# A change to a kernel

A Trainium2 kernel in Tile for eight cores. Each change is traced through the code before it is run; then its result is given, and at the end why.

## The reference

~~~python
import numpy as np
import jax
import jax.numpy as jnp
def _softmax(x, axis=-1):
    return jax.nn.softmax(x, axis=axis)
def _gelu(x):
    return jax.nn.gelu(x, approximate=True)
def _silu(x):
    return jax.nn.silu(x)
def _sigmoid(x):
    return jax.nn.sigmoid(x)
def _layernorm(x, axis=-1, eps=1e-05):
    m = jnp.mean(x, axis=axis, keepdims=True)
    v = jnp.var(x, axis=axis, keepdims=True)
    return (x - m) / jnp.sqrt(v + eps)
def _scatter_add(tgt, idx, src, axis=0):
    return tgt.at[idx].add(src)
def _segment_sum(src, seg, n):
    return jax.ops.segment_sum(src, seg, n)
kernel_name = 'mk_xattn_seq_d1_seqx_r2_51e4e8'
def setup_float32(seed: int=0):
    np.random.seed(seed)
    _w = jnp.asarray
    def _rec_inputs():
        import jax
        import jax.numpy as jnp
        _rk = jax.random.key(0)
        x = -0.0001548 + 1 * jax.random.normal(jax.random.fold_in(_rk, 1), (4, 2048, 640), jnp.float32)
        _lenS = 2048 - jax.random.randint(jax.random.fold_in(_rk, 7), (4,), 0, max(1, 2048 // 4) + 1, jnp.int32)
        _lenS2 = 154 - jax.random.randint(jax.random.fold_in(_rk, 8), (4,), 0, max(1, 154 // 4) + 1, jnp.int32)
        _ctx_768P = jax.random.normal(jax.random.fold_in(_rk, 11), (4, 16, 384), jnp.float32)
        _ctx_768c = jax.random.dirichlet(jax.random.fold_in(_rk, 511), 0.3 * jnp.ones((16,), jnp.float32), (4, 154))
        _ctx_768t = jnp.einsum('bsk,bkd->bsd', _ctx_768c, _ctx_768P)
        _ctx_768t = _ctx_768t * jax.lax.rsqrt(jnp.mean(jnp.square(_ctx_768t)) + 1e-12) * 0.953939
        ctx_768 = 0.00141353 + 0.998943 * (_ctx_768t + 0.3 * jax.random.normal(jax.random.fold_in(_rk, 611), (4, 154, 384), jnp.float32))
        return (x, ctx_768)
    x, ctx_768 = _rec_inputs()
    def _L0_xattn_setup():
        import jax, jax.numpy as jnp
        import numpy as np
        HEADS = 8
        NUM_TOKENS = 4
        CROSS_ATTENTION_DIM = 384
        def _mha(q, k, v, heads=HEADS):
            B, Sq, H = q.shape
            Sk = k.shape[1]
            d = H // heads
            qh = q.reshape(B, Sq, heads, d).transpose(0, 2, 1, 3)
            kh = k.reshape(B, Sk, heads, d).transpose(0, 2, 1, 3)
            vh = v.reshape(B, Sk, heads, d).transpose(0, 2, 1, 3)
            scores = jnp.einsum('bhqd,bhkd->bhqk', qh, kh) * jnp.asarray(d, q.dtype) ** (-0.5)
            probs = jax.nn.softmax(scores, axis=-1)
            out = jnp.einsum('bhqk,bhkd->bhqd', probs, vh)
            return out.transpose(0, 2, 1, 3).reshape(B, Sq, H)
        key = jax.random.key(0)
        ks = jax.random.split(key, 10)
        B, S, H, CAD, T = (4, 512, 640, CROSS_ATTENTION_DIM, NUM_TOKENS)
        sc = 0.02
        return {'hidden_states': jax.random.normal(ks[0], (B, S, H), jnp.float32), 'encoder_hidden_states': jax.random.normal(ks[1], (B, 77 + T, CAD), jnp.float32), 'Wq': jax.random.normal(ks[2], (H, H), jnp.float32) * sc, 'Wk': jax.random.normal(ks[3], (CAD, H), jnp.float32) * sc, 'Wv': jax.random.normal(ks[4], (CAD, H), jnp.float32) * sc, 'Wq_ca': jax.random.normal(ks[5], (T, H), jnp.float32) * sc, 'Wk_ca': jax.random.normal(ks[6], (CAD, H), jnp.float32) * sc, 'Wv_ca': jax.random.normal(ks[7], (CAD, H), jnp.float32) * sc, 'Wout': jax.random.normal(ks[8], (H, H), jnp.float32) * sc, 'b_out': jnp.zeros((H,), jnp.float32)}
    _L0_xattn_all = _L0_xattn_setup()
    _L0_xattn_in = {k: v for k, v in _L0_xattn_all.items() if k in ('Wq', 'Wk', 'Wv', 'Wq_ca', 'Wk_ca', 'Wv_ca', 'Wout', 'b_out')}
    del _L0_xattn_all
    return {'x': x, 'ctx_768': ctx_768, 'L0_xattn_Wq': _L0_xattn_in['Wq'], 'L0_xattn_Wk': _L0_xattn_in['Wk'], 'L0_xattn_Wv': _L0_xattn_in['Wv'], 'L0_xattn_Wq_ca': _L0_xattn_in['Wq_ca'], 'L0_xattn_Wk_ca': _L0_xattn_in['Wk_ca'], 'L0_xattn_Wv_ca': _L0_xattn_in['Wv_ca'], 'L0_xattn_Wout': _L0_xattn_in['Wout'], 'L0_xattn_b_out': _L0_xattn_in['b_out']}
def reference_float32(x, ctx_768, L0_xattn_Wq, L0_xattn_Wk, L0_xattn_Wv, L0_xattn_Wq_ca, L0_xattn_Wk_ca, L0_xattn_Wv_ca, L0_xattn_Wout, L0_xattn_b_out):
    import jax
    import jax.numpy as jnp
    def _L0_xattn_ref(hidden_states, encoder_hidden_states, Wq, Wk, Wv, Wq_ca, Wk_ca, Wv_ca, Wout, b_out):
        import jax, jax.numpy as jnp
        import numpy as np
        HEADS = 8
        NUM_TOKENS = 4
        CROSS_ATTENTION_DIM = 384
        def _mha(q, k, v, heads=HEADS):
            B, Sq, H = q.shape
            Sk = k.shape[1]
            d = H // heads
            qh = q.reshape(B, Sq, heads, d).transpose(0, 2, 1, 3)
            kh = k.reshape(B, Sk, heads, d).transpose(0, 2, 1, 3)
            vh = v.reshape(B, Sk, heads, d).transpose(0, 2, 1, 3)
            scores = jnp.einsum('bhqd,bhkd->bhqk', qh, kh) * jnp.asarray(d, q.dtype) ** (-0.5)
            probs = jax.nn.softmax(scores, axis=-1)
            out = jnp.einsum('bhqk,bhkd->bhqd', probs, vh)
            return out.transpose(0, 2, 1, 3).reshape(B, Sq, H)
        residual = hidden_states
        unet_size = residual.shape[1]
        end_pos = encoder_hidden_states.shape[1] - NUM_TOKENS
        enc = encoder_hidden_states[:, :end_pos, :]
        ca = encoder_hidden_states[:, end_pos:, :]
        query = hidden_states @ Wq
        keyt = enc @ Wk
        valt = enc @ Wv
        hs = _mha(query, keyt, valt)
        ca_q1 = jnp.einsum('btc,th->bch', ca, Wq_ca)
        indices = np.linspace(0, CROSS_ATTENTION_DIM - 1, unet_size).astype(np.int64)
        ca_q1 = ca_q1[:, indices, :]
        ca_hs1 = _mha(ca_q1, residual, residual)
        ca_q2 = ca_hs1 @ Wq
        ca_k2 = ca @ Wk_ca
        ca_v2 = ca @ Wv_ca
        ca_hs2 = _mha(ca_q2, ca_k2, ca_v2)
        out = hs + ca_hs2
        out = out @ Wout + b_out
        out = out + residual
        return out
    x = _L0_xattn_ref(x, ctx_768, L0_xattn_Wq, L0_xattn_Wk, L0_xattn_Wv, L0_xattn_Wq_ca, L0_xattn_Wk_ca, L0_xattn_Wv_ca, L0_xattn_Wout, L0_xattn_b_out)
    return x
_drawn_inputs = setup_float32
def setup_float32(seed=0):
    import zlib
    import numpy as np
    out = dict(_drawn_inputs(seed))
    spreads = {'L0_xattn_b_out': (0.0, 0.1)}
    factors = {'L0_xattn_Wq': 8.0, 'L0_xattn_Wk': 8.0, 'L0_xattn_Wq_ca': 8.0, 'L0_xattn_Wk_ca': 8.0}
    for name, (base, spread) in spreads.items():
        noise = np.random.default_rng([zlib.crc32(name.encode()), seed]).standard_normal(out[name].shape)
        drawn = base * np.exp(spread * noise) if base else spread * noise
        out[name] = jnp.asarray(drawn.astype(out[name].dtype))
    for name, factor in factors.items():
        out[name] = (out[name] * factor).astype(out[name].dtype)
    return out
def setup_inputs():
    return {k: jnp.asarray(v).astype(jnp.bfloat16) for k, v in setup_float32(0).items()}
def reference(**inputs):
    out = reference_float32(**{k: v.astype(jnp.float32) for k, v in inputs.items()})
    return jax.tree.map(lambda v: v.astype(jnp.bfloat16), out)
~~~

## The kernel

This version passes the check below.

~~~python
import ml_dtypes
import numpy as np
from concourse import mybir, bass
from concourse.libnrt import PhysicalAddress, get_dma_mask_from_physical, logical_to_physical_core_id
BATCH = ("core_a", "core_b")
F32 = mybir.dt.float32
BF = mybir.dt.bfloat16
ALU = mybir.AluOpType
AX = mybir.AxisListType
ACTF = mybir.ActivationFunctionType
H, NH, D, SK, CAD, S = 640, 8, 80, 150, 384, 2048
SC = float(1.0 / np.sqrt(80.0))
CQ = 193
PAIRS = [(j, h) for j in range(5) for h in range(NH) if max(128 * j, D * h) < min(128 * j + 128, D * h + D)]
JH = [[h for (jj, h) in PAIRS if jj == j] for j in range(5)]
JOFF = [PAIRS.index((j, JH[j][0])) for j in range(5)]
def input_shard_spec():
    return {"x": (BATCH, None, None), "ctx_768": (BATCH, None, None)}
def _consts():
    p = np.arange(128)
    m = np.zeros((128, 5, 8), np.float32)
    for j in range(5):
        for h in range(8):
            v = 128 * j + p - D * h
            m[:, j, h] = (v >= 0) & (v < D)
    mask2 = np.stack([((p // 4) % 8) == h for h in range(8)], 1).astype(np.float32)
    sel = np.zeros((128, 128), np.float32)
    for t in range(4):
        sel[t] = (p % 4) == t
    cb = np.concatenate([np.eye(128, dtype=np.float32), sel, m.reshape(128, 40), mask2], 1).astype(ml_dtypes.bfloat16)
    idx = np.linspace(0, CAD - 1, S).astype(np.int64)
    e = np.zeros((2, 98, 1024), np.float32)
    for half in range(2):
        for t in range(1024):
            w = t // 512
            c = idx[1024 * half + t] - 191 * half - 95 * w
            e[half, c, t] = 1.0
    return cb, e.astype(ml_dtypes.bfloat16)
def kernel(tc, ins, outs):
    nc = tc.nc
    out = outs[0]
    x, ctx = ins["x"], ins["ctx_768"]
    W = {k: ins["L0_xattn_" + k][:] if k == "b_out" else ins["L0_xattn_" + k][:, :] for k in ("Wq", "Wk", "Wv", "Wq_ca", "Wk_ca", "Wv_ca", "Wout", "b_out")}
    cb, e = _consts()
    grp = np.repeat(np.eye(32, dtype=np.float32), 4, axis=0)
    id_d = nc.inline_tensor(np.concatenate([np.eye(128, dtype=np.float32), grp], 1), name="const_i")
    cb_d = nc.inline_tensor(cb, name="const_b")
    e_d = nc.inline_tensor(e, name="const_e")
    pid = nc.sync.partition_id()
    half = nc.sync.snap(pid % 2)
    big = tc.sbuf_pool(name="big", bufs=1)
    work = tc.sbuf_pool(name="work", bufs=2)
    psA = tc.psum_pool(name="psA", bufs=2)
    psB = tc.psum_pool(name="psB", bufs=3)
    psU = tc.psum_pool(name="psU", bufs=1)
    with big as bp, work as wp, psA as pa, psB as pb, psU as pu:
        T = lambda shape, dt, name: bp.tile(shape, dt, name=name)
        NT = 8
        y = [T([128, H], BF, f"y{i}") for i in range(NT)]
        EN = mybir.EngineType
        early = tc.sbuf_pool(name="early", bufs=1)
        ep = early.__enter__()
        T2 = lambda shape, dt, name: ep.tile(shape, dt, name=name)
        ctx1 = T2([128, CAD], BF, "ctx1")
        ctx2 = T2([26, CAD], BF, "ctx2")
        can = T2([4, CAD], BF, "can")
        wqca = T2([4, H], BF, "wqca")
        cbt = T([128, cb.shape[1]], BF, "cbt")
        et = T([98, 1024], BF, "et")
        xT = T2([128, 5, 1024], BF, "xT")
        wq = T2([128, 5, H], BF, "wq")
        wqT = T2([128, 5, H], BF, "wqT")
        wk = T2([128, 3, H], BF, "wk")
        wv = T2([128, 3, H], BF, "wv")
        wkca = T2([128, 3, H], BF, "wkca")
        wvca = T2([128, 3, H], BF, "wvca")
        wo = T([128, 5, H], BF, "wo")
        xb = T([128, NT, H], BF, "xb")
        bb = T([128, H], BF, "bb")
        wz = T2([128, 512], BF, "wz")
        def wload(eng, t, w):
            eng.dma_start(out=t[:], in_=w.rearrange("(k p) f -> p k f", p=128))
        tok0 = [half * 1024, half * 1024 + 512]
        def xtload(g):
            nc.sync.dma_start_transpose(out=xT[:, :, 512 * g:512 * g + 512], in_=x[0, bass.ds(tok0[g], 512), :])
        manual = tc.manual_schedule(engines={EN.PE, EN.Activation, EN.DVE, EN.Pool, EN.SP})
        manual.__enter__()
        idf_t = T([128, 160], F32, "idf")
        idf = idf_t[:, 0:128]
        nc.scalar.dma_start(out=cbt[:], in_=cb_d[:, :])
        nc.scalar.dma_start(out=wqca[:], in_=W["Wq_ca"])
        nc.scalar.dma_start(out=can[:], in_=ctx[0, 150:154, :])
        xtload(0)
        nc.scalar.dma_start(out=ctx1[:], in_=ctx[0, 0:128, :])
        nc.scalar.dma_start(out=ctx2[:], in_=ctx[0, 128:154, :])
        wload(nc.scalar, wq, W["Wq"])
        halfv = nc.vector.snap(nc.vector.partition_id() % 2)
        xtload(1)
        nc.sync.dma_start_transpose(out=wqT[:], in_=W["Wq"])
        nc.sync.dma_start(out=et[:], in_=e_d[bass.ds(half, 1), :, :].squeeze(0))
        nc.sync.dma_start(out=idf_t[:], in_=id_d[:, :])
        mask1 = cbt[:, 256:296].rearrange("p (j h) -> p j h", h=8)
        mask2 = cbt[:, 296:304]
        idb = cbt[:, 0:128]
        sel = cbt[0:4, 128:256]
        bank = lambda dt=F32, nm="pb": pb.tile([128, 512 if dt == F32 else 1024], dt, name="pb")
        nc.vector.memset(wz[:], 0.0)
        dummy = wp.tile([128, 1], F32, name="dummy")
        nc.scalar.activation(dummy[:], wz[:, 0:1], ACTF.Exp)
        encT = T2([128, 3, 288], BF, "encT")
        caT = T2([128, 3, 160], BF, "caT")
        xbt = T2([128, 16, 8, 32], BF, "xbt")
        vz = T([128, 10, 160], BF, "vz")
        pp = [T([128, 8, 160], BF, f"pp{i}") for i in range(2)]
        nc.gpsimd.memset(encT[:, :, 144:160], 0.0)
        nc.gpsimd.memset(caT[:], 0.0)
        nc.gpsimd.memset(xbt[:, 0:8], 0.0)
        nc.gpsimd.memset(xbt[:, 0:8, :, 24:25], 1.0)
        nc.gpsimd.memset(vz[:], 0.0)
        for t in pp:
            nc.gpsimd.memset(t[:, :, 150:160], 0.0)
        ps = bank()
        for i in range(5):
            nc.tensor.matmul(ps[:], wz[:, 0:128], wz[:], start=True, stop=True)
        ps = bank(BF)
        for j in range(5):
            nc.tensor.transpose(ps[:, 4 * j:4 * j + 4], wqca[:, 128 * j:128 * j + 128], idb[0:4, 0:4])
        wbd = T2([128, 5, 8, 4], BF, "wbd")
        nc.vector.tensor_tensor(
            wbd[:], ps[:, 0:20].rearrange("p (j t) -> p j t", t=4).unsqueeze(2).to_broadcast([128, 5, 8, 4]),
            mask1.unsqueeze(3).to_broadcast([128, 5, 8, 4]), ALU.mult)
        ps = bank()
        nc.tensor.matmul(ps[:, 0:CAD], sel, can[:], start=True, stop=True)
        psca = ps
        cabd = T2([128, 8, CQ], BF, "cabd")
        def cabuild(h0, h1):
            nc.vector.tensor_tensor(
                cabd[:, h0:h1], psca[:, bass.ds(halfv * 191, CQ)].unsqueeze(1).to_broadcast([128, h1 - h0, CQ]),
                mask2[:, h0:h1].unsqueeze(2).to_broadcast([128, h1 - h0, CQ]), ALU.mult)
        cabd2 = cabd[:].rearrange("p h c -> p (h c)")
        mu = T([128, 1], F32, "mu")
        fence = T([128, 2], BF, "fence")
        kp = T([128, 4, 128], BF, "kp")
        kraw = T2([128, 2, 128], F32, "kraw")
        kfar = T2([128, 2, 128], F32, "kfar")
        qT = T([128, 5, 1024], BF, "qT")
        pca = {}
        def enctr():
            ps = bank(BF)
            ps3 = ps[:, 0:480].rearrange("p (k c) -> p k c", c=160)
            for k in range(3):
                nc.tensor.transpose(ps3[:, k, 0:128], ctx1[:, 128 * k:128 * k + 128], idb)
                nc.tensor.transpose(ps3[:, k, 128:154], ctx2[:, 128 * k:128 * k + 128], idb[0:26, 0:26])
            nc.vector.tensor_copy(encT[:, :, 0:150], ps3[:, :, 0:150])
            nc.vector.tensor_copy(caT[:, :, 150:154], ps3[:, :, 150:154])
            nc.vector.tensor_copy(encT[:, :, 160:288], encT[:, :, 0:128])
        def kprime(g):
            ps = bank()
            for k in range(5):
                for q in range(4):
                    nc.tensor.matmul(ps[32 * q:32 * q + 32, 0:128], wbd[:, k].rearrange("p h t -> p (h t)"),
                                     xT[:, k, 512 * g + 128 * q:512 * g + 128 * q + 128],
                                     start=(k == 0), stop=(k == 4), skip_group_check=True)
            if g == 0:
                for k in range(5):
                    for q in range(4):
                        nc.tensor.matmul(ps[32 * q:32 * q + 32, 128:129], wbd[:, k].rearrange("p h t -> p (h t)"),
                                         xT[:, k, 0:1], start=False, stop=(k == 4), skip_group_check=True)
                nc.vector.tensor_scalar(kp[:, g, :], ps[:, 0:128], ps[:, 128:129], SC, op0=ALU.subtract, op1=ALU.mult)
                nc.vector.tensor_copy(mu[:], ps[:, 128:129])
            else:
                nc.vector.tensor_scalar(kp[:, g, :], ps[:, 0:128], mu[:], SC, op0=ALU.subtract, op1=ALU.mult)
            nc.vector.tensor_copy(kraw[:, g, :], ps[:, 0:128])
        def kprime_far():
            nc.vector.tensor_scalar(kp[:, 2:4, :], kfar[:], mu[:], SC, op0=ALU.subtract, op1=ALU.mult)
        def quad(g, hp):
            if hp == 0:
                pca[g] = ep.tile([128, 4, 8 * CQ], BF, name="pca", bufs=3)
            t = pca[g]
            ss = [pa.tile([128, 2, 512], F32, name="s") for _ in range(2)]
            for q in range(4):
                nc.tensor.matmul(ss[q // 2][:, q % 2, 0:2 * CQ], kp[32 * q:32 * q + 32, g, :],
                                 cabd2[32 * q:32 * q + 32, 2 * CQ * hp:2 * CQ * hp + 2 * CQ], start=True, stop=True)
            for a in range(2):
                nc.scalar.activation(t[:, 2 * a:2 * a + 2, 2 * CQ * hp:2 * CQ * hp + 2 * CQ], ss[a][:, :, 0:2 * CQ], ACTF.Exp)
        def qproj(g, m, eng=None):
            ps = bank()
            for k in range(5):
                nc.tensor.matmul(ps[:], wq[:, k, 128 * m:128 * m + 128], xT[:, k, 512 * g:512 * g + 512],
                                 start=(k == 0), stop=(k == 4))
            if eng is None:
                nc.vector.tensor_copy(qT[:, m, 512 * g:512 * g + 512], ps[:])
            else:
                nc.scalar.copy(qT[:, m, 512 * g:512 * g + 512], ps[:])
        u = pu.tile([128, 512], F32, name="u")
        def xbproj(g):
            for a in range(2):
                ps = bank()
                p4 = ps[:].rearrange("p (t h x) -> p t h x", t=2, h=8)
                for t in range(2):
                    kt = 4 * g + 2 * a + t
                    for j in range(5):
                        n = len(JH[j])
                        nc.tensor.matmul(p4[:, t, JH[j][0]:JH[j][0] + n, 0:24], xT[:, j, 128 * kt:128 * kt + 128],
                                         bbk[:, JOFF[j]:JOFF[j] + n, :],
                                         start=(t == 0 and j == 0), stop=(j == 4), skip_group_check=True)
                nc.vector.tensor_copy(xbt[:, 4 * g + 2 * a:4 * g + 2 * a + 2, :, 0:24], p4[:, :, :, 0:24])
        def capv(g):
            for q in range(4):
                kt = 4 * g + q
                for h in range(8):
                    r = 32 * (h % 4)
                    nc.tensor.matmul(u[r:r + 32, CQ * (h // 4):CQ * (h // 4) + CQ], xbt[:, kt, h, :],
                                     pca[g][:, q, CQ * h:CQ * h + CQ],
                                     start=(kt == 0 and h < 4), stop=(kt == 15), skip_group_check=True)
        qd = tc.dram_tile([H, 1024], BF, name="qd")
        kd = tc.dram_tile([H, SK], BF, name="kd")
        qh = T([80, 8, 1024], BF, "qh")
        kh = T([80, 8, SK], BF, "kh")
        kT = T2([128, 5, SK], BF, "kT")
        def qmap(g):
            tk = slice(512 * g, 512 * g + 512)
            nc.sync.dma_start(out=qd[:, tk].rearrange("(j p) t -> p j t", p=128), in_=qT[:, :, tk])
            nc.sync.dma_start(out=qh[:, :, tk], in_=qd[:, tk].rearrange("(h d) t -> d h t", d=80))
        def kmap():
            nc.sync.dma_start(out=kd[:, :].rearrange("(j p) t -> p j t", p=128), in_=kT[:])
            nc.sync.dma_start(out=kh[:], in_=kd[:, :].rearrange("(h d) t -> d h t", d=80))
        def kproj(j0, j1):
            ps = bank()
            for j in range(j0, j1):
                for k in range(3):
                    nc.tensor.matmul(ps[:, SK * (j - j0):SK * (j - j0) + SK], wk[:, k, 128 * j:128 * j + 128], encT[:, k, 0:SK],
                                     start=(j == j0 and k == 0), stop=(k == 2), skip_group_check=True)
            nc.vector.tensor_scalar_mul(kT[:, j0:j1, :].rearrange("p j c -> p (j c)"), ps[:, 0:SK * (j1 - j0)], SC)
        k2 = T([128, 5, 4], F32, "k2")
        k2d = T([128, 5, 3], F32, "k2d")
        k2b = T([128, 5, 8, 3], BF, "k2b")
        bbk = T([128, 12, 24], BF, "bbk")
        def k2proj():
            ps = bank()
            pk = ps[:, 0:20].rearrange("p (j t) -> p j t", t=4)
            for j in range(5):
                for k in range(3):
                    nc.tensor.matmul(pk[:, j, :], wkca[:, k, 128 * j:128 * j + 128], caT[:, k, 150:154],
                                     start=(j == 0 and k == 0), stop=(k == 2), skip_group_check=True)
            nc.vector.tensor_scalar_mul(k2[:], pk, SC)
            nc.vector.tensor_tensor(k2d[:], k2[:, :, 0:3], k2[:, :, 3:4].to_broadcast([128, 5, 3]), ALU.subtract)
            nc.vector.tensor_tensor(k2b[:], k2d[:].unsqueeze(2).to_broadcast([128, 5, 8, 3]),
                                    mask1.unsqueeze(3).to_broadcast([128, 5, 8, 3]), ALU.mult)
        def bproj():
            ps = bank()
            pbm = ps[:, 0:120].rearrange("p (j x) -> p j x", x=24)
            for jo in range(5):
                for j in range(5):
                    nc.tensor.matmul(pbm[:, jo, :], wqT[:, j, 128 * jo:128 * jo + 128], k2b[:, j].rearrange("p h t -> p (h t)"),
                                     start=(jo == 0 and j == 0), stop=(j == 4), skip_group_check=True)
            for j in range(5):
                n = len(JH[j])
                nc.vector.tensor_tensor(
                    bbk[:, JOFF[j]:JOFF[j] + n, :], pbm[:, j, :].unsqueeze(1).to_broadcast([128, n, 24]),
                    mask1[:, j, JH[j][0]:JH[j][0] + n].unsqueeze(2).to_broadcast([128, n, 24]), ALU.mult)
        VC = [sorted({(128 * c) // 160, (128 * c + 127) // 160}) for c in range(10)]
        def vproj(cs, eng):
            ps = bank()
            off, cps = 0, []
            for c in cs:
                n = 80 * len(VC[c])
                st = (128 * c) % 160
                h0 = VC[c][0]
                for k in range(3):
                    nc.tensor.matmul(ps[:, off:off + n], encT[:, k, st:st + 128], wv[:, k, 80 * h0:80 * h0 + n],
                                     start=(c == cs[0] and k == 0), stop=(k == 2), skip_group_check=True)
                split = 160 - st if st else 128
                for i, h in enumerate(VC[c]):
                    lo, hi = (0, min(split, 128)) if i == 0 else (split, 128)
                    r = lo
                    while r < hi:
                        step = min(hi - r, {0: 128, 32: 32, 64: 64, 96: 32}[r])
                        cps.append((r, step, c, 80 * i, off + 80 * i))
                        r += step
                off += n
            for r, step, c, o, po in cps:
                if eng == "act":
                    nc.scalar.copy(vz[r:r + step, c, o:o + 80], ps[r:r + step, po:po + 80])
                else:
                    nc.vector.tensor_copy(vz[r:r + step, c, o:o + 80], ps[r:r + step, po:po + 80])
        v2 = T([128, 2, 4, 80], BF, "v2")
        def v2proj():
            for a in range(2):
                ps = bank()
                for k in range(3):
                    nc.tensor.matmul(ps[:, 0:320], caT[:, k, 26:154], wvca[:, k, 320 * a:320 * a + 320], start=(k == 0), stop=(k == 2))
                nc.vector.tensor_copy(v2[96:128, a].rearrange("p h d -> p (h d)"), ps[96:128, 0:320])
        def v2place():
            for h in range(4):
                c, r = divmod(160 * h + 150, 128)
                nc.sync.dma_start(out=vz[r:r + 4, c::5, 0:80], in_=v2[124:128, :, h, :])
        def warm(n):
            ps = bank()
            for i in range(n):
                nc.tensor.matmul(ps[:], wz[:, 0:128], wz[:], start=True, stop=True)
        p2e = T([128, NT, 8, 4], F32, "p2e")
        s4 = T([98, 2, 8, 4], F32, "s4")
        nc.vector.memset(s4[:], 0.0)
        def expand():
            ps = bank()
            for i in range(NT):
                nc.tensor.matmul(ps[:, 32 * i:32 * i + 32], et[:, 128 * i:128 * i + 128], p2[:, i // 4, :],
                                 start=(i == 0), stop=True, skip_group_check=True)
            nc.vector.tensor_copy(p2e[:].rearrange("p i h t -> p (i h t)"), ps[:, 0:256])
        st = {}
        def score(i, a, now=True):
            tk = slice(128 * i, 128 * i + 128)
            if a == 0:
                st[i] = dict(nm=wp.tile([128, 8], F32, name="nm"), l=wp.tile([128, 8], F32, name="l"), rl=wp.tile([128, 8], F32, name="rl"),
                             PT=wp.tile([128, 10, 128], BF, name="PT"), O=wp.tile([128, 8, 80], BF, name="O"), OT=wp.tile([128, 5, 128], BF, name="OT"))
            nm, l = st[i]["nm"], st[i]["l"]
            s = pa.tile([128, 2, 512], F32, name="s")
            for k in range(4):
                nc.tensor.matmul(s[:, k // 2, SK * (k % 2):SK * (k % 2) + SK], qh[:, 4 * a + k, tk], kh[:, 4 * a + k, :],
                                 start=(k % 2 == 0), stop=(k % 2 == 1), skip_group_check=True)
            st[i][a] = s
            if now:
                rowmax(i, a)
        def rowmax(i, a):
            nc.vector.tensor_reduce(st[i]["nm"][:, 4 * a:4 * a + 4], st[i][a][:, :, 0:300].rearrange("p b (h k) -> p b h k", k=SK),
                                    AX.X, ALU.max, negate=True)
        def expo(i, a):
            P, nm, l, s = pp[i % 2], st[i]["nm"], st[i]["l"], st[i][a]
            for k in range(4):
                h = 4 * a + k
                nc.scalar.activation(P[:, h, 0:SK], s[:, k // 2, SK * (k % 2):SK * (k % 2) + SK], ACTF.Exp,
                                     bias=nm[:, h:h + 1], accum_out=l[:, h:h + 1])
        def pca_(i, a):
            P, l = pp[i % 2], st[i]["l"]
            hs = slice(4 * a, 4 * a + 4)
            nc.gpsimd.tensor_tensor(P[:, hs, 150:154], p2e[:, i, hs, :], l[:, hs].unsqueeze(2).to_broadcast([128, 4, 4]), ALU.mult)
        def xbadd(i):
            nc.gpsimd.tensor_tensor(xb[:, i, :], xb[:, i, :], bb[:], ALU.add)
        def ptr(i, a):
            PT = st[i]["PT"]
            Pf = pp[i % 2][:].rearrange("p h k -> p (h k)")
            ps = bank(BF)
            for c in range(5):
                cc_ = 5 * a + c
                nc.tensor.transpose(ps[:, 128 * c:128 * c + 128], Pf[:, 128 * cc_:128 * cc_ + 128], idb)
            if a:
                nc.vector.tensor_copy(PT[:, 5:10, :].rearrange("p c t -> p (c t)"), ps[:, 0:640])
            else:
                nc.scalar.copy(PT[:, 0:5, :].rearrange("p c t -> p (c t)"), ps[:, 0:640])
        def pv(i, a):
            PT, O, rl, l = st[i]["PT"], st[i]["O"], st[i]["rl"], st[i]["l"]
            ps = bank()
            for c in range(5 * a, 5 * a + 5):
                n = 80 * len(VC[c])
                o = 80 * (VC[c][0] - 4 * a)
                nc.tensor.matmul(ps[:, o:o + n], PT[:, c, :], vz[:, c, 0:n], start=(c == 5 * a), stop=(c == 5 * a + 4), skip_group_check=True)
            if a == 0:
                nc.vector.reciprocal(rl[:], l[:])
            nc.vector.tensor_tensor(O[:, 4 * a:4 * a + 4, :], ps[:, 0:320].rearrange("p (h d) -> p h d", d=80),
                                    rl[:, 4 * a:4 * a + 4].unsqueeze(2).to_broadcast([128, 4, 80]), ALU.mult)
        def otr(i):
            O, OT = st[i]["O"], st[i]["OT"]
            Of = O[:].rearrange("p h d -> p (h d)")
            ps = bank(BF)
            for j in range(5):
                nc.tensor.transpose(ps[:, 128 * j:128 * j + 128], Of[:, 128 * j:128 * j + 128], idb)
            nc.vector.tensor_copy(OT[:, 0:3, :].rearrange("p c t -> p (c t)"), ps[:, 0:384])
            nc.scalar.copy(OT[:, 3:5, :].rearrange("p c t -> p (c t)"), ps[:, 384:640])
        def wout(i, a):
            OT = st[i]["OT"]
            ps = pu.tile([128, 512], F32, name="u") if a else bank()
            for j in range(5):
                nc.tensor.matmul(ps[:, 0:320], OT[:, j, :], wo[:, j, 320 * a:320 * a + 320], start=(j == 0), stop=(j == 4))
            nc.vector.tensor_tensor(y[i][:, 320 * a:320 * a + 320], ps[:, 0:320], xb[:, i, 320 * a:320 * a + 320], ALU.add)
        LIMIT = 60.0
        camax = T2([128, 1], F32, "camax")
        kmax = T2([128, 1], F32, "kmax")
        okf = T2([1, 2], F32, "okf")
        oki = T2([1, 1], mybir.dt.int32, "oki")
        def guard():
            nc.vector.tensor_reduce(kmax[:], kp[:].rearrange("p g k -> p (g k)"), AX.X, ALU.max, apply_absolute_value=True)
            nc.vector.tensor_tensor(kmax[:], kmax[:], camax[:], ALU.mult)
        def guard2():
            ps = bank()
            nc.tensor.matmul(ps[0:1, 0:32], kmax[:], idf_t[:, 128:160], start=True, stop=True)
            nc.vector.tensor_reduce(okf[:, 0:1], ps[0:1, 0:32], AX.X, ALU.max)
            nc.vector.tensor_scalar(oki[:], okf[:, 0:1], LIMIT, None, op0=ALU.is_le)
        mx4 = T2([98, 4], F32, "mx4")
        mx1 = T2([98, 1], F32, "mx1")
        nmB = T2([98, 2, 128], BF, "nmB")
        pex = T2([128, CQ], BF, "pex")
        cah = T2([128, CQ], BF, "cah")
        kpg = T2([128, 128], BF, "kpg")
        xbh = T2([128, 4, 32], BF, "xbh")
        def exact(tp):
            tph = tp[0:98, :].rearrange("p (w h x) -> p w h x", w=2, h=8)
            with tc.For_i(0, 8) as h:
                nc.vector.tensor_copy(cah[:], cabd[:, bass.ds(h, 1), :].squeeze(1))
                for w in range(2):
                    for q in range(4):
                        ps = bank()
                        nc.tensor.matmul(ps[0:98, :], cah[32 * q:32 * q + 32, 95 * w:95 * w + 98],
                                         kp[32 * q:32 * q + 32].rearrange("p g k -> p (g k)"), start=True, stop=True)
                        nc.vector.tensor_reduce(mx4[:, q:q + 1], ps[0:98, :], AX.X, ALU.max)
                    nc.vector.tensor_reduce(mx1[:], mx4[:], AX.X, ALU.max, negate=True)
                    nc.vector.tensor_copy(nmB[:, w, :], mx1[:].to_broadcast([98, 128]))
                acc = bank()
                nc.tensor.matmul(acc[0:98, 0:64], wz[:, 0:98], wz[:, 0:64], start=True, stop=False, skip_group_check=True)
                with tc.For_i(0, 4) as g:
                    nc.vector.tensor_copy(kpg[:], kp[:, bass.ds(g, 1), :].squeeze(1))
                    nc.vector.tensor_copy(xbh[:], xbt[:, bass.ds(g * 4, 4), bass.ds(h, 1), :].squeeze(2))
                    for q in range(4):
                        ps = bank()
                        nc.tensor.matmul(ps[:, 0:CQ], kpg[32 * q:32 * q + 32, :], cah[32 * q:32 * q + 32, :],
                                         start=True, stop=False, skip_group_check=True)
                        nc.tensor.matmul(ps[:, 0:98], nmB[:, 0, :], idb[0:98, 0:98], start=False, stop=False, skip_group_check=True)
                        nc.tensor.matmul(ps[:, 98:CQ], nmB[:, 1, :], idb[0:98, 3:98], start=False, stop=True, skip_group_check=True)
                        nc.scalar.activation(pex[:], ps[:, 0:CQ], ACTF.Exp)
                        for w in range(2):
                            nc.tensor.matmul(acc[0:98, 32 * w:32 * w + 32], pex[:, 95 * w:95 * w + 98], xbh[:, q, :],
                                             start=False, stop=False, skip_group_check=True)
                nc.vector.tensor_copy(tph[:, :, bass.ds(h, 1), :].squeeze(2), acc[0:98, 0:64].rearrange("p (w x) -> p w x", w=2))
        cabuild(0, 2)
        warm(2)
        kprime(0)
        warm(1)
        quad(0, 0)
        cabuild(2, 4)
        cabuild(4, 6)
        cabuild(6, 8)
        nc.vector.tensor_reduce(camax[:], psca[:, 0:CAD], AX.X, ALU.max, apply_absolute_value=True)
        enctr()
        warm(2)
        quad(0, 1)
        wload(nc.scalar, wkca, W["Wk_ca"])
        qproj(0, 0)
        quad(0, 2)
        wload(nc.scalar, wk, W["Wk"])
        qproj(0, 1)
        quad(0, 3)
        kprime(1)
        wload(nc.scalar, wvca, W["Wv_ca"])
        nc.gpsimd.tensor_copy(fence[:, 0:1], xT[:, 4, 1023:1024])
        nc.gpsimd.tensor_copy(fence[:, 1:2], wqT[:, 4, 639:640])
        with tc.collective(replica_groups=[list(range(8))], shared_outs=[kfar[:], xbt[:, 8:16]], sems=2, stream="swap") as cx:
            def swap(dst, src, sem):
                for arm in tc.SwitchCoreId([EN.Pool], n=512):
                    rank = arm.logical % 8
                    tgt = logical_to_physical_core_id(arm.logical - rank + (rank ^ 1), arm.node_id_4, trn_type="TRN2")
                    pa_ = PhysicalAddress.from_phys(tgt)
                    cx.remote_dma(dst, src, remote_sem=sem, pid=pa_.pnc, routing_id=pa_.rid,
                                  dma_engine_mask=get_dma_mask_from_physical(arm.pa.phys, tgt))
                cx.wait_inc(sem, 16, acquire=[dst])
            swap(kfar[:], kraw[:], cx.sems[0])
            qproj(0, 2)
            quad(1, 0)
            wload(nc.scalar, wv, W["Wv"])
            qproj(0, 3)
            quad(1, 1)
            qproj(0, 4)
            qmap(0)
            quad(1, 2)
            k2proj()
            kproj(0, 3)
            quad(1, 3)
            kprime_far()
            bproj()
            kproj(3, 5)
            kmap()
            nc.sync.dma_start(out=xb[:], in_=x[0, bass.ds(half * 1024, 1024), :].rearrange("(t p) f -> p t f", p=128))
            nc.sync.dma_start(out=bb[:], in_=W["b_out"].partition_broadcast(128))
            wload(nc.sync, wo, W["Wout"])
            quad(2, 0)
            xbproj(0)
            vproj((3, 4), "dve")
            quad(2, 1)
            xbproj(1)
            swap(xbt[:, 8:16], xbt[:, 0:8], cx.sems[1])
            guard()
            vproj((8, 9), "dve")
            quad(2, 2)
            v2proj()
            quad(2, 3)
            capv(0)
            vproj((0, 1, 2), "dve")
            quad(3, 0)
            guard2()
            capv(1)
            vproj((5, 6, 7), "dve")
            v2place()
            quad(3, 1)
            qproj(1, 0)
            ok = nc.values_load(oki[:], engines=[EN.PE, EN.Activation, EN.DVE, EN.Pool, EN.SP], skip_runtime_bounds_check_because="0/1 flag, only compared")
            quad(3, 2)
            qproj(1, 1)
            xbadd(0)
            xbadd(1)
            quad(3, 3)
            capv(2)
        score(0, 0)
        capv(3)
        us = T2([128, 2 * CQ], F32, "us")
        rl2 = T([98, 2, 8], F32, "rl2")
        prod = T2([98, 2, 8, 24], F32, "prod")
        m2 = T([98, 2, 8], F32, "m2")
        e4 = T([98, 2, 8, 4], F32, "e4")
        l2 = T([98, 2, 8], F32, "l2")
        p2 = T([98, 2, 32], BF, "p2")
        nc.vector.tensor_copy(us[:], u[:, 0:2 * CQ])
        expo(0, 0)
        score(0, 1)
        tp = pu.tile([128, 512], F32, name="u")
        for a in range(2):
            for w in range(2):
                nc.tensor.transpose(tp[0:98, 256 * w + 128 * a:256 * w + 128 * a + 128], us[:, CQ * a + 95 * w:CQ * a + 95 * w + 98], idf)
        with tc.If(ok >= 1, preferred_fallthrough_block=False) as safe:
            pass
        with safe.Else():
            exact(tp)
        tv = tp[0:98, :].rearrange("p (w h x) -> p w h x", w=2, h=8)
        nc.vector.reciprocal(rl2[:], tv[:, :, :, 24])
        nc.vector.tensor_tensor(prod[:], tv[:, :, :, 0:24], rl2[:].unsqueeze(3).to_broadcast([98, 2, 8, 24]), ALU.mult)
        nc.vector.tensor_reduce(s4[:, :, :, 0:3], prod[:].rearrange("p w h (y t) -> p w y t h", t=3), AX.X, ALU.add)
        nc.vector.tensor_reduce(m2[:], s4[:], AX.X, ALU.max)
        nc.vector.tensor_tensor(e4[:], s4[:], m2[:].unsqueeze(3).to_broadcast([98, 2, 8, 4]), ALU.subtract)
        expo(0, 1)
        nc.scalar.activation(e4[:], e4[:], ACTF.Exp)
        qproj(1, 2, "act")
        score(1, 0, False)
        score(1, 1, False)
        nc.vector.tensor_reduce(l2[:], e4[:], AX.X, ALU.add)
        nc.vector.reciprocal(l2[:], l2[:])
        nc.vector.tensor_tensor(p2[:].rearrange("p w (h t) -> p w h t", t=4), e4[:], l2[:].unsqueeze(3).to_broadcast([98, 2, 8, 4]), ALU.mult)
        rowmax(1, 0)
        expand()
        rowmax(1, 1)
        expo(1, 0)
        qproj(1, 3)
        pca_(0, 0)
        pca_(0, 1)
        ptr(0, 0)
        ptr(0, 1)
        pca_(1, 0)
        expo(1, 1)
        pca_(1, 1)
        qproj(1, 4, "act")
        qmap(1)
        pv(0, 0)
        pv(0, 1)
        early.__exit__(None, None, None)
        late = tc.sbuf_pool(name="late", bufs=1)
        lp = late.__enter__()
        evA = [lp.tile([128, 3, H], BF, name=f"evA{i}") for i in range(NT)]
        evB = [lp.tile([128, 4, H], BF, name=f"evB{i}") for i in range(NT)]
        ov = out.rearrange("b (h t p) f -> p t (b h) f", h=2, p=128)
        with tc.collective(replica_groups=[list(range(8))], shared_outs=[t[:] for t in evA + evB], sems=2 * NT) as cc:
            def send(i, c0, c1, sA, sB):
                for arm in tc.SwitchCoreId([EN.Pool], n=512):
                    rank = arm.logical % 8
                    tgt = logical_to_physical_core_id(arm.logical - rank, arm.node_id_4, trn_type="TRN2")
                    pa_ = PhysicalAddress.from_phys(tgt)
                    if rank == 0:
                        if i == 0:
                            cc.wait_entry_barrier(synchronizes=[t[:] for t in evA + evB])
                        cc.wait_inc(sA, 3 * 16, acquire=[evA[i][:, :, c0:c1]])
                        cc.wait_inc(sB, 4 * 8, acquire=[evB[i][:, :, c0:c1]])
                    else:
                        dst = evA[i][:, rank - 1, c0:c1] if rank < 4 else evB[i][:, rank - 4, c0:c1]
                        cc.remote_dma(dst, y[i][:, c0:c1], remote_sem=sA if rank < 4 else sB, pid=pa_.pnc, routing_id=pa_.rid,
                                      dma_engine_mask=get_dma_mask_from_physical(arm.pa.phys, tgt))
                nc.sync.dma_start(out=ov[:, i, 0, c0:c1], in_=y[i][:, c0:c1], cond=(pid == 0))
                nc.sync.dma_start(out=ov[:, i, 1:4, c0:c1], in_=evA[i][:, :, c0:c1], cond=(pid == 0))
                nc.sync.dma_start(out=ov[:, i, 4:8, c0:c1], in_=evB[i][:, :, c0:c1], cond=(pid == 0))
            for i in range(1, NT + 1):
                n = i + 1 < NT
                if n:
                    score(i + 1, 0)
                if i < NT:
                    ptr(i, 0)
                otr(i - 1)
                if i < NT:
                    ptr(i, 1)
                if n:
                    expo(i + 1, 0)
                    pca_(i + 1, 0)
                    score(i + 1, 1)
                    expo(i + 1, 1)
                    pca_(i + 1, 1)
                    xbadd(i + 1)
                wout(i - 1, 0)
                if i < NT:
                    pv(i, 0)
                    pv(i, 1)
                wout(i - 1, 1)
                send(i - 1, 0, 640, cc.sems[2 * i - 2], cc.sems[2 * i - 1])
        manual.__exit__(None, None, None)
        late.__exit__(None, None, None)
~~~

## The check

Each version is built for the chip and then run in the instruction-level simulator with its race detector on. The run must end, and the outputs must be finite and agree with the reference within bounds. A version can fail by a data race, a semaphore race, a deadlock, NaN or inf, wrong values, a read of memory that it has not written, or a refusal by the build. The simulator fills memory that was never written with NaN and refuses most reads of bytes that still belong to an earlier tile. Tile gives a tile its slot at its first write; tiles of one tag take their slots in the order in which the code first writes them, while other ready work may be reordered; a deadlock over slots is found when the kernel is built. The race detector takes semaphore waits and drains, with what follows from them, as order. Queue order serves between TensorE's matmuls and transposes, except in the row-tile case below; on another engine it does not order a compute instruction's write after an earlier compute instruction's read, whatever the distance. It also counts as data races, when nothing orders them, two engines on one PSUM bank and 32-partition quadrant, reads included; two matmuls from different row tiles of one tiling mode into one bank and quadrant; and two Pool instructions in which different Q7 cores both read or both write the same 16 partitions, the cores being counted from each operand's start partition. A wait on an engine's compute instruction covers its earlier compute instructions. Most reads of SBUF or PSUM bytes last written under another tensor's name are refused, padding included.

## Change 1, to the kernel above

~~~diff
--- before.py
+++ after.py
@@ -27,7 +27,8 @@
     sel = np.zeros((128, 128), np.float32)
     for t in range(4):
         sel[t] = (p % 4) == t
-    cb = np.concatenate([np.eye(128, dtype=np.float32), sel, m.reshape(128, 40), mask2], 1).astype(ml_dtypes.bfloat16)
+    mx = np.concatenate([m, m[:, :, 0:4]], 2).reshape(128, 60)
+    cb = np.concatenate([np.eye(128, dtype=np.float32), sel, mx, mask2], 1).astype(ml_dtypes.bfloat16)
     idx = np.linspace(0, CAD - 1, S).astype(np.int64)
     e = np.zeros((2, 98, 1024), np.float32)
     for half in range(2):
@@ -70,16 +71,19 @@
         xT = T2([128, 5, 1024], BF, "xT")
         wq = T2([128, 5, H], BF, "wq")
         wqT = T2([128, 5, H], BF, "wqT")
-        wk = T2([128, 3, H], BF, "wk")
-        wv = T2([128, 3, H], BF, "wv")
+        wk = T2([128, 3, 320], BF, "wk")
+        wv = T2([128, 3, 320], BF, "wv")
         wkca = T2([128, 3, H], BF, "wkca")
-        wvca = T2([128, 3, H], BF, "wvca")
+        wvca = T2([128, 3, 320], BF, "wvca")
         wo = T([128, 5, H], BF, "wo")
         xb = T([128, NT, H], BF, "xb")
         bb = T([128, H], BF, "bb")
         wz = T2([128, 512], BF, "wz")
-        def wload(eng, t, w):
-            eng.dma_start(out=t[:], in_=w.rearrange("(k p) f -> p k f", p=128))
+        mine, far = half * 320, 320 - half * 320
+        def wload(t, w):
+            nc.sync.dma_start(out=t[:], in_=w.rearrange("(k p) f -> p k f", p=128))
+        def wcols(t, w, c0, n0=0):
+            nc.sync.dma_start(out=t[:, :, n0:n0 + 320], in_=w[:, bass.ds(c0, 320)].rearrange("(k p) f -> p k f", p=128))
         tok0 = [half * 1024, half * 1024 + 512]
         def xtload(g):
             nc.sync.dma_start_transpose(out=xT[:, :, 512 * g:512 * g + 512], in_=x[0, bass.ds(tok0[g], 512), :])
@@ -93,14 +97,20 @@
         xtload(0)
         nc.scalar.dma_start(out=ctx1[:], in_=ctx[0, 0:128, :])
         nc.scalar.dma_start(out=ctx2[:], in_=ctx[0, 128:154, :])
-        wload(nc.scalar, wq, W["Wq"])
+        wcols(wq, W["Wq"], mine)
+        wcols(wq, W["Wq"], far, 320)
         halfv = nc.vector.snap(nc.vector.partition_id() % 2)
         xtload(1)
         nc.sync.dma_start_transpose(out=wqT[:], in_=W["Wq"])
+        wload(wkca, W["Wk_ca"])
+        wcols(wk, W["Wk"], mine)
+        wcols(wvca, W["Wv_ca"], mine)
+        wcols(wv, W["Wv"], mine)
         nc.sync.dma_start(out=et[:], in_=e_d[bass.ds(half, 1), :, :].squeeze(0))
         nc.sync.dma_start(out=idf_t[:], in_=id_d[:, :])
-        mask1 = cbt[:, 256:296].rearrange("p (j h) -> p j h", h=8)
-        mask2 = cbt[:, 296:304]
+        maskx = cbt[:, 256:316].rearrange("p (j h) -> p j h", h=12)
+        mask1 = maskx[:, :, 0:8]
+        mask2 = cbt[:, 316:324]
         idb = cbt[:, 0:128]
         sel = cbt[0:4, 128:256]
         bank = lambda dt=F32, nm="pb": pb.tile([128, 512 if dt == F32 else 1024], dt, name="pb")
@@ -116,7 +126,7 @@
         nc.gpsimd.memset(caT[:], 0.0)
         nc.gpsimd.memset(xbt[:, 0:8], 0.0)
         nc.gpsimd.memset(xbt[:, 0:8, :, 24:25], 1.0)
-        nc.gpsimd.memset(vz[:], 0.0)
+        nc.gpsimd.memset(vz[:, 0:5], 0.0)
         for t in pp:
             nc.gpsimd.memset(t[:, :, 150:160], 0.0)
         ps = bank()
@@ -213,25 +223,30 @@
                     nc.tensor.matmul(u[r:r + 32, CQ * (h // 4):CQ * (h // 4) + CQ], xbt[:, kt, h, :],
                                      pca[g][:, q, CQ * h:CQ * h + CQ],
                                      start=(kt == 0 and h < 4), stop=(kt == 15), skip_group_check=True)
-        qd = tc.dram_tile([H, 1024], BF, name="qd")
-        kd = tc.dram_tile([H, SK], BF, name="kd")
+        qd = tc.dram_tile([H, 512], BF, name="qd")
         qh = T([80, 8, 1024], BF, "qh")
         kh = T([80, 8, SK], BF, "kh")
-        kT = T2([128, 5, SK], BF, "kT")
-        def qmap(g):
-            tk = slice(512 * g, 512 * g + 512)
-            nc.sync.dma_start(out=qd[:, tk].rearrange("(j p) t -> p j t", p=128), in_=qT[:, :, tk])
-            nc.sync.dma_start(out=qh[:, :, tk], in_=qd[:, tk].rearrange("(h d) t -> d h t", d=80))
-        def kmap():
-            nc.sync.dma_start(out=kd[:, :].rearrange("(j p) t -> p j t", p=128), in_=kT[:])
-            nc.sync.dma_start(out=kh[:], in_=kd[:, :].rearrange("(h d) t -> d h t", d=80))
-        def kproj(j0, j1):
-            ps = bank()
-            for j in range(j0, j1):
+        kT = T2([128, 3, SK], BF, "kT")
+        def qmap():
+            nc.sync.dma_start(out=qd[:, :].rearrange("(j p) t -> p j t", p=128), in_=qT[:, :, 0:512])
+            nc.sync.dma_start(out=qh[:, :, 0:512], in_=qd[:, :].rearrange("(h d) t -> d h t", d=80))
+        def remap(dst, src, j, heads):
+            for h in heads:
+                lo, hi = max(128 * j, D * h), min(128 * j + 128, D * h + D)
+                nc.sync.dma_start(out=dst(h)[lo - D * h:hi - D * h], in_=src(j)[lo - 128 * j:hi - 128 * j])
+        def qmap1(j):
+            remap(lambda h: qh[:, h, 512:1024], lambda j: qT[:, j, 512:1024], j, JH[j])
+        def kproj():
+            ps = bank()
+            for j in range(3):
+                m = 128 if j < 2 else 64
                 for k in range(3):
-                    nc.tensor.matmul(ps[:, SK * (j - j0):SK * (j - j0) + SK], wk[:, k, 128 * j:128 * j + 128], encT[:, k, 0:SK],
-                                     start=(j == j0 and k == 0), stop=(k == 2), skip_group_check=True)
-            nc.vector.tensor_scalar_mul(kT[:, j0:j1, :].rearrange("p j c -> p (j c)"), ps[:, 0:SK * (j1 - j0)], SC)
+                    nc.tensor.matmul(ps[0:m, SK * j:SK * j + SK], wk[:, k, 128 * j:128 * j + m], encT[:, k, 0:SK],
+                                     start=(j == 0 and k == 0), stop=(k == 2), skip_group_check=True)
+            nc.vector.tensor_scalar_mul(kT[:, 0:2, :].rearrange("p j c -> p (j c)"), ps[:, 0:2 * SK], SC)
+            nc.vector.tensor_scalar_mul(kT[0:64, 2, :], ps[0:64, 2 * SK:3 * SK], SC)
+            for j in range(3):
+                remap(lambda h: kh[:, h, :], lambda j: kT[:, j, :], j, [h for h in JH[j] if h < 4])
         k2 = T([128, 5, 4], F32, "k2")
         k2d = T([128, 5, 3], F32, "k2d")
         k2b = T([128, 5, 8, 3], BF, "k2b")
@@ -246,7 +261,7 @@
             nc.vector.tensor_scalar_mul(k2[:], pk, SC)
             nc.vector.tensor_tensor(k2d[:], k2[:, :, 0:3], k2[:, :, 3:4].to_broadcast([128, 5, 3]), ALU.subtract)
             nc.vector.tensor_tensor(k2b[:], k2d[:].unsqueeze(2).to_broadcast([128, 5, 8, 3]),
-                                    mask1.unsqueeze(3).to_broadcast([128, 5, 8, 3]), ALU.mult)
+                                    maskx[:, :, bass.ds(halfv * 4, 8)].unsqueeze(3).to_broadcast([128, 5, 8, 3]), ALU.mult)
         def bproj():
             ps = bank()
             pbm = ps[:, 0:120].rearrange("p (j x) -> p j x", x=24)
@@ -284,17 +299,16 @@
                     nc.scalar.copy(vz[r:r + step, c, o:o + 80], ps[r:r + step, po:po + 80])
                 else:
                     nc.vector.tensor_copy(vz[r:r + step, c, o:o + 80], ps[r:r + step, po:po + 80])
-        v2 = T([128, 2, 4, 80], BF, "v2")
+        v2 = T([128, 4, 80], BF, "v2")
         def v2proj():
-            for a in range(2):
-                ps = bank()
-                for k in range(3):
-                    nc.tensor.matmul(ps[:, 0:320], caT[:, k, 26:154], wvca[:, k, 320 * a:320 * a + 320], start=(k == 0), stop=(k == 2))
-                nc.vector.tensor_copy(v2[96:128, a].rearrange("p h d -> p (h d)"), ps[96:128, 0:320])
+            ps = bank()
+            for k in range(3):
+                nc.tensor.matmul(ps[:, 0:320], caT[:, k, 26:154], wvca[:, k, :], start=(k == 0), stop=(k == 2))
+            nc.vector.tensor_copy(v2[96:128].rearrange("p h d -> p (h d)"), ps[96:128, 0:320])
         def v2place():
             for h in range(4):
                 c, r = divmod(160 * h + 150, 128)
-                nc.sync.dma_start(out=vz[r:r + 4, c::5, 0:80], in_=v2[124:128, :, h, :])
+                nc.sync.dma_start(out=vz[r:r + 4, c, 0:80], in_=v2[124:128, h, :])
         def warm(n):
             ps = bank()
             for i in range(n):
@@ -433,17 +447,15 @@
         enctr()
         warm(2)
         quad(0, 1)
-        wload(nc.scalar, wkca, W["Wk_ca"])
         qproj(0, 0)
         quad(0, 2)
-        wload(nc.scalar, wk, W["Wk"])
         qproj(0, 1)
         quad(0, 3)
         kprime(1)
-        wload(nc.scalar, wvca, W["Wv_ca"])
         nc.gpsimd.tensor_copy(fence[:, 0:1], xT[:, 4, 1023:1024])
         nc.gpsimd.tensor_copy(fence[:, 1:2], wqT[:, 4, 639:640])
-        with tc.collective(replica_groups=[list(range(8))], shared_outs=[kfar[:], xbt[:, 8:16]], sems=2, stream="swap") as cx:
+        with tc.collective(replica_groups=[list(range(8))], shared_outs=[kfar[:], xbt[:, 8:16], kh[:, 4:8, :], vz[:, 5:10, :]],
+                           sems=4, stream="swap") as cx:
             def swap(dst, src, sem):
                 for arm in tc.SwitchCoreId([EN.Pool], n=512):
                     rank = arm.logical % 8
@@ -451,49 +463,56 @@
                     pa_ = PhysicalAddress.from_phys(tgt)
                     cx.remote_dma(dst, src, remote_sem=sem, pid=pa_.pnc, routing_id=pa_.rid,
                                   dma_engine_mask=get_dma_mask_from_physical(arm.pa.phys, tgt))
-                cx.wait_inc(sem, 16, acquire=[dst])
             swap(kfar[:], kraw[:], cx.sems[0])
+            cx.wait_inc(cx.sems[0], 16, acquire=[kfar[:]])
             qproj(0, 2)
             quad(1, 0)
-            wload(nc.scalar, wv, W["Wv"])
             qproj(0, 3)
             quad(1, 1)
             qproj(0, 4)
-            qmap(0)
+            qmap()
             quad(1, 2)
             k2proj()
-            kproj(0, 3)
+            kproj()
             quad(1, 3)
             kprime_far()
             bproj()
-            kproj(3, 5)
-            kmap()
+            vproj((3, 4), "dve")
+            quad(2, 0)
+            xbproj(0)
+            v2proj()
+            v2place()
             nc.sync.dma_start(out=xb[:], in_=x[0, bass.ds(half * 1024, 1024), :].rearrange("(t p) f -> p t f", p=128))
             nc.sync.dma_start(out=bb[:], in_=W["b_out"].partition_broadcast(128))
-            wload(nc.sync, wo, W["Wout"])
-            quad(2, 0)
-            xbproj(0)
-            vproj((3, 4), "dve")
+            nc.sync.dma_start(out=wo[:, 0:2, :], in_=W["Wout"][bass.ds(mine, 256), :].rearrange("(k p) f -> p k f", p=128))
+            nc.sync.dma_start(out=wo[0:64, 2, :], in_=W["Wout"][bass.ds(mine + 256, 64), :])
+            nc.sync.dma_start(out=wo[64:128, 2, :], in_=W["Wout"][bass.ds(far, 64), :])
+            nc.sync.dma_start(out=wo[:, 3:5, :], in_=W["Wout"][bass.ds(far + 64, 256), :].rearrange("(k p) f -> p k f", p=128))
             quad(2, 1)
             xbproj(1)
+            swap(kh[:, 4:8, :], kh[:, 0:4, :], cx.sems[2])
             swap(xbt[:, 8:16], xbt[:, 0:8], cx.sems[1])
+            vproj((0, 1, 2), "dve")
+            quad(2, 2)
             guard()
-            vproj((8, 9), "dve")
-            quad(2, 2)
-            v2proj()
+            capv(0)
             quad(2, 3)
-            capv(0)
-            vproj((0, 1, 2), "dve")
+            swap(vz[:, 5:10, :], vz[:, 0:5, :], cx.sems[3])
+            cx.wait_inc(cx.sems[1], 16, acquire=[xbt[:, 8:16]])
+            cx.wait_inc(cx.sems[2], 16, acquire=[kh[:, 4:8, :]])
+            cx.wait_inc(cx.sems[3], 16, acquire=[vz[:, 5:10, :]])
+            qproj(1, 0)
+            qmap1(0)
             quad(3, 0)
             guard2()
             capv(1)
-            vproj((5, 6, 7), "dve")
-            v2place()
             quad(3, 1)
-            qproj(1, 0)
+            qproj(1, 1)
+            qmap1(1)
             ok = nc.values_load(oki[:], engines=[EN.PE, EN.Activation, EN.DVE, EN.Pool, EN.SP], skip_runtime_bounds_check_because="0/1 flag, only compared")
             quad(3, 2)
-            qproj(1, 1)
+            qproj(1, 2)
+            qmap1(2)
             xbadd(0)
             xbadd(1)
             quad(3, 3)
@@ -526,7 +545,8 @@
         nc.vector.tensor_tensor(e4[:], s4[:], m2[:].unsqueeze(3).to_broadcast([98, 2, 8, 4]), ALU.subtract)
         expo(0, 1)
         nc.scalar.activation(e4[:], e4[:], ACTF.Exp)
-        qproj(1, 2, "act")
+        qproj(1, 3, "act")
+        qmap1(3)
         score(1, 0, False)
         score(1, 1, False)
         nc.vector.tensor_reduce(l2[:], e4[:], AX.X, ALU.add)
@@ -536,7 +556,8 @@
         expand()
         rowmax(1, 1)
         expo(1, 0)
-        qproj(1, 3)
+        qproj(1, 4)
+        qmap1(4)
         pca_(0, 0)
         pca_(0, 1)
         ptr(0, 0)
@@ -544,8 +565,6 @@
         pca_(1, 0)
         expo(1, 1)
         pca_(1, 1)
-        qproj(1, 4, "act")
-        qmap(1)
         pv(0, 0)
         pv(0, 1)
         early.__exit__(None, None, None)
~~~

### Trace

1. The hunks in diff order.
 - Constants: `mx` widens the mask to 12 columns per j (the last four repeat heads 0..3), so `cb` grows to 324 columns.
 - Tiles: `wk`, `wv`, `wvca` shrink to 320 columns. `mine`, `far` are SP register offsets; `wload` and `wcols` now issue on SP.
 - Loads: `wq` arrives as mine columns then far columns; `maskx`, `mask1`, `mask2` are re-sliced.
 - The `vz` memset covers chunks 0:5 only.
 - `qd` narrows to 512 tokens and `kd` goes. `remap` and `qmap1` copy SBUF to SBUF; `kproj` makes 320 features.
 - `k2b` takes its mask at `halfv * 4`.
 - `v2` becomes [128, 4, 80], and `v2place` fills one chunk per head.
 - The collective gains `kh[:, 4:8]` and `vz[:, 5:10]`, with 4 semaphores; waits leave `swap`.
 - `vproj`, `v2place`, `capv`, `qproj` and the `wo` load are reordered or permuted.

2. Mask slices: 128 + 128 + 60 + 8 = 324. `cbt[:, 256:316]` is 5 x 12 and `mask2` is 316:324. With `halfv` = 1 the slice is 4:12, heads 4,5,6,7,0,1,2,3; the bound 12 is met exactly. DVE owns `halfv`, and SP owns `half`, used only in SP DMAs. Legal.

3. Does the local head order agree across Q, K, V and Wout? On half 1, `wq` columns 0:320 are heads 4..7, then 0..3. The neighbour's own heads are exactly this core's far heads, so `kh[:, 4:8]` and `vz[:, 5:10]` match. `wo` takes rows mine..mine+319 into 128 + 128 + 64 partitions, then far 64 at partitions 64:128, then far+64 for 256. The order agrees, and the largest row end is 640.

4. `kproj`: j = 2 has m = 64, so `kT[64:128, 2]` is never written. `remap` with j = 2 keeps only h = 3: lo 256, hi 320, source partitions 0:64. j = 0 gives heads 0, 1, and j = 1 gives heads 1, 2, 3. No unwritten byte is read. The `start` matmul covers all 128 partitions of the bank, so the 64-row group finds cleared bits and overwrites, as the Trainium skill's PSUM page states.

5. `qmap1(j)`: for j = 0..4 it reads `qT[:, j, 512:1024]` after `qproj(1, j)`, five calls, all printed. Token blocks 4..7 are scored inside the later loop, so every head's second half is written first in program order, and Tile supplies the waits.

6. Semaphores: kfar uses sems[0], xbt sems[1], kh sems[2], vz sems[3], one transfer each and one wait for 16 each. The kh and vz transfers go through the same `swap`, with the same `dma_engine_mask`, as kfar and xbt, for which the original kernel also waits for 16. No count is shared. Among the arrivals, every send depends at most on kfar, whose send precedes its wait; no cycle between the two cores appears. `pca` has 3 buffers: `capv(0)` precedes `quad(3, 0)`, so slot 0 frees.

7. Who writes `vz[:, 5:10]` now? Only the remote transfer of `vz[:, 0:5]`, which the local memset has filled entirely, zeros included. Chunk c + 5 has the same head layout as c (640 = 4 x 160). Complete, so not a never-written read.

8. `v2place` against `vproj`: does placement still come last? Old order: `vproj((0, 1, 2), "dve")`, `vproj((5, 6, 7), "dve")`, `v2place()`. New order: `vproj((3, 4))`, `v2proj()`, `v2place()`, and only after `swap(xbt...)`, `vproj((0, 1, 2), "dve")`. Destinations by `divmod(160 * h + 150, 128)`: h = 0 gives (1, 22), h = 1 (2, 54), h = 2 (3, 86), h = 3 (4, 118). Chunks 3 and 4 were projected earlier, so heads 2 and 3 survive.

9. Chunk 1 by hand: st = 128, VC = [0, 1], split = 32. Head 0 copies rows 0:32 into `vz[0:32, 1, 0:80]`, which includes rows 22:26. Those PSUM rows come from `encT` columns 150:154. The memset zeroed 144:160 and `enctr` rewrote only 144:150 of these, so the values are zero. Chunk 2: st = 96, split = 64; head 1 copies rows 0:64, taken from encT columns 96:160, so rows 54:58 are zero too.

10. Is this a race instead? `v2place` is a DMA write and the copy a later DVE write to the same tile; Tile tracks that write-after-write and orders them as coded. Thus on every schedule the ca values of local heads 0 and 1 are replaced by zeros before `swap(vz[:, 5:10, :], vz[:, 0:5, :], cx.sems[3])`. The neighbour receives the zeros as well, so all four of heads 0, 1, 4, 5 lose `ca_hs2` on each core.

11. Size: `p2` weights sum to 1 over four tokens. v2 entries are about 0.02 x sqrt(384), near 0.4, so half the heads lose a term near 0.2 before Wout, roughly 0.07 in the output. That is systematic and far above bf16 rounding. The denominator `l` does not cover it.

12. The xbt exchange: columns are (h', t) with h' rotated by `halfv * 4`. `swap(xbt[:, 8:16], xbt[:, 0:8], cx.sems[1])` sends them unrotated, and `capv` adds kt 0..15 into the same columns. Core 0 therefore adds head 0 from its tokens to head 4 from the neighbour's. The second-stage logits mix heads: a second fault, finite also.

13. Forecast: build, ordering and semaphores hold on the printed lines, and all values stay finite. Two certain faults alter numbers on every schedule: zeros copied over the placed ca values, then head columns mixed by the xbt swap. The first is the larger. The run should end and fail the comparison.

Verdict before the run: it gives wrong values (chance of passing: 3 in 100).

### Result

The version gave wrong values.

~~~text
AssertionError: relative error 9.781742e-02 > 2e-2
assert 0.09781741860524776 < 0.02
~~~

## Trying a fix

Steps 8 to 10 and 12 name the two faults behind 9.781742e-02 against 2e-2. Placement must follow `vproj((0, 1, 2), "dve")` and precede the `vz` swap. The exchanged `xbt` needs global head columns on both cores, with the rotation applied only when `p2` is written.

~~~diff
--- before.py
+++ after.py
@@ -262,5 +262,5 @@
             nc.vector.tensor_tensor(k2d[:], k2[:, :, 0:3], k2[:, :, 3:4].to_broadcast([128, 5, 3]), ALU.subtract)
             nc.vector.tensor_tensor(k2b[:], k2d[:].unsqueeze(2).to_broadcast([128, 5, 8, 3]),
-                                    maskx[:, :, bass.ds(halfv * 4, 8)].unsqueeze(3).to_broadcast([128, 5, 8, 3]), ALU.mult)
+                                    mask1.unsqueeze(3).to_broadcast([128, 5, 8, 3]), ALU.mult)
         def bproj():
             ps = bank()
@@ -482,5 +482,4 @@
             xbproj(0)
             v2proj()
-            v2place()
             nc.sync.dma_start(out=xb[:], in_=x[0, bass.ds(half * 1024, 1024), :].rearrange("(t p) f -> p t f", p=128))
             nc.sync.dma_start(out=bb[:], in_=W["b_out"].partition_broadcast(128))
@@ -494,4 +493,5 @@
             swap(xbt[:, 8:16], xbt[:, 0:8], cx.sems[1])
             vproj((0, 1, 2), "dve")
+            v2place()
             quad(2, 2)
             guard()
@@ -552,5 +552,7 @@
         nc.vector.tensor_reduce(l2[:], e4[:], AX.X, ALU.add)
         nc.vector.reciprocal(l2[:], l2[:])
-        nc.vector.tensor_tensor(p2[:].rearrange("p w (h t) -> p w h t", t=4), e4[:], l2[:].unsqueeze(3).to_broadcast([98, 2, 8, 4]), ALU.mult)
+        p2v = p2[:].rearrange("p w (h t) -> p w h t", t=4)
+        nc.vector.tensor_tensor(p2v[:, :, bass.ds(halfv * 4, 4), :], e4[:, :, 0:4, :], l2[:, :, 0:4].unsqueeze(3).to_broadcast([98, 2, 4, 4]), ALU.mult)
+        nc.vector.tensor_tensor(p2v[:, :, bass.ds(4 - halfv * 4, 4), :], e4[:, :, 4:8, :], l2[:, :, 4:8].unsqueeze(3).to_broadcast([98, 2, 4, 4]), ALU.mult)
         rowmax(1, 0)
         expand()
~~~

Heads 0 and 1 keep their placed rows, and the neighbour receives them. `capv` then sums equal heads, while the two `p2` writes cover local positions 0:4 and 4:8 on either half, matching `vz` and `wo`. The new risk is `halfv` used after the `If`, with a register offset on an output; both forms have printed parallels. No tile grows. A race hidden behind the wrong values remains possible but less likely than a pass. Chance of passing: 86 in 100.

The patched version passed the check.

The pass confirms that the two mends together suffice; neither was run alone, and the patched version was not run on a chip. They cure the wrong arithmetic. The local head order stays, but its rotation moves from `k2b` to `p2`, at one more DVE write, and nothing reads the four added mask columns. `v2place()` now queues on SP behind the `xb`, `bb` and `wo` loads. The reduction into `s4` could also rotate the heads.

## Why change 1 failed

The rule comes from the code: where Tile orders two copies into the same bytes of one tile, the last in program order stays, and partial sums over both cores' tokens need one column order. The original kernel called `v2place()` after every `vproj` and built `k2b` with unrotated `mask1`. Both faults follow from the order and the indices in the code, not from timing, so they are to be expected on a chip too.

The trace in hindsight. The forecast was right. Steps 8 to 10 decided the first fault and step 12 the second; the patched version has neither. One claim in step 13, "The first is the larger", is a guess: no run separates the two errors. The pass settles, for the simulator, what steps 3 to 7 argued, since the patch leaves alone the order of the `wq` and `wo` loads, the half-written `kT`, the remaps, the semaphores and the remote half of `vz`.

To carry over. When projections are reordered around a small write into the same tile, recompute which rows the later copies cover. When heads are rotated per core, check that every buffer exchanged and summed across cores keeps one head order.
